# A change to a kernel

A Trainium2 kernel in raw Bass. Each change is traced through the code before it is run; then its result is given, and at the end why.

## The inputs

From the reference program:

~~~python
kernel_name = 'mk_adj_resnorm_d4_adj_r2_d7a6da'
~~~

The reference program's inputs, by name, type and shape:

~~~text
x: float32 [128, 64, 256]
adj: float32 [128, 64, 64]
nodemask: bool [128, 64]
L0_gnn_W_qkv: float32 [256, 1536]
L0_gnn_W_out: float32 [512, 256]
L0_gnn_b_out: float32 [256]
L1_gnn_W: float32 [256, 512]
L2_gnn_W1: float32 [512, 256]
L2_gnn_b1: float32 [512]
L2_gnn_gamma: float32 [512]
L2_gnn_beta: float32 [512]
L2_gnn_W2: float32 [256, 512]
L2_gnn_b2: float32 [256]
L3_gnn_Wqk: float32 [256, 256]
L3_gnn_bqk: float32 [256]
L3_gnn_Wl: float32 [256, 256]
L3_gnn_bl: float32 [256]
L3_gnn_Wr: float32 [256, 256]
L3_gnn_Wd: float32 [256, 1]
L3_gnn_bd: float32 [256]
~~~

## The kernel

This version passes the check below. Parts that the changes do not touch are left out, as marked.

~~~python
from contextlib import ExitStack
import concourse.bass as bass
from concourse import mybir
ALU = mybir.AluOpType
ACT = mybir.ActivationFunctionType
AX = mybir.AxisListType
F32 = mybir.dt.float32
F32R = mybir.dt.float32r
BF16 = mybir.dt.bfloat16
U8 = mybir.dt.uint8
P = 128
N = 64
D = 256
B = 128
H = 8
DH = 64
HID = 512
T = 4
GRP = B * N // (T * P)
TOK = T * P
C = D // P
HP = H // 2
HC = HID // P
# ... lines 24 to 55 stand in the diff
    ("D", "qk", 0), ("A", "mixmat", 0), ("B", "graph_b", 0), ("B", "agg", 0), ("B", "graph_c", 0), ("D", "qk", 1),
    ("B", "agg", 1), ("D", "y3", 0), ("A", "shift", 0), ("A", "shift", 1), ("D", "sim", 0), ("B", "scale1", 0),
    ("D", "y3", 1), ("A", "soft", 0), ("D", "y3", 2), ("D", "agg3", 0), ("D", "y3", 3), ("D", "agg3", 1),
    ("D", "agg3", 2), ("B", "spread", 0), ("B", "spread", 1), ("D", "agg3", 3), ("A", "soft", 1), ("B", "hid_lo", 0),
# ... lines 60 to 80 left out
SEQ = [[] for _ in range(8)]
# ... lines 82 to 89 left out
READ_OUT = {
    "mixmat": "mix_ready", "q": "q_ready", "k": "k_ready", "v": "v_ready", "pT": "pT_ready", "oT": "oT_lo",
    "out0": "sum0_ready", "turn1": "turn1_lo", "y1": "y1_ready", "agg": "agg_out",
    "cnt": "dsum", "sym": "g_ready", "gT": "gT_ready", "spread": "spread_lo",
    "up": "relu_ready", "stat": "msq_ready", "down": "down_ready", "hyper": "sum2_ready", "turn3": "turn3_lo",
# ... lines 95 to 101 stand in the diff
    "attn_ready": 4, "pT_ready": 4, "oT_hi": 4, "oT_lo": 4,
    "sum0_ready": 2, "stats0": 4, "mv0": 4, "var0": 2, "rstd0": 2, "x1_ready": 2,
    "turn1_hi": 2, "turn1_lo": 2, "y1_ready": 4, "agg_out": 2, "degA_ready": 1,
# ... lines 105 to 115 left out
def graph_layers(nc, x, x_t, adj, adj_t, adj_row0, mask_rows, wqkv, w_out, b_out, w_mean_t, w1_t, b1_c, gamma_c, beta_c, w2_t, b2,
                 wqk_t, bqk_c, wl_t, bl, wr_t, wd_r, bd_r, ident_c, ones3_c, mrow_c, out):
    with ExitStack() as ctx:
        def sb(name, shape, dt=F32):
            return ctx.enter_context(nc.sbuf_tensor(name, shape, dt))
        def split(name, shape):
# ... lines 122 to 171 left out
        adjB = sb("adjB", [P, T, P])
        deg = sb("deg", [P, T])
        degm = sb("degm", [P, T])
        rdeg = sb("rdeg", [P, T])
        degA = sb("degA", [P, T])
        gT = sb("gT", [P, T, P])
# ... lines 178 to 197 left out
        yb = r[:, C:2 * C, :].rearrange("p a (b d) -> p (a b) d", d=D)
        yw = sb("yw", [P, T, D])
# ... lines 200 to 203 left out
        sT = adjC
        yl = sb("yl", [P, T, D + 1])
        yr = sb("yr", [P, T, D])
        simeps = sb("simeps", [P, T])
        simrec = sb("simrec", [P, T])
        xl = [sb(f"x{i + 1}", [P, T, D]) for i in range(3)]
        xl.append(xl[2])
        stats = [sb(f"stats{i}", [P, T, 6]) for i in range(4)]
        mv = [sb(f"mv{i}", [P, T, 2]) for i in range(4)]
        var = [sb(f"var{i}", [P, T]) for i in range(5)]
        rstd = [sb(f"rstd{i}", [P, T]) for i in range(5)]
        def lent(ap, n, m):
            return ap.rearrange("p (c n) -> p c n", n=m)[:, 0:n, :]
        def flat(ap):
            return ap.rearrange("p t n -> p (t n)")
# ... lines 219 to 227 left out
        SEM = {n: ctx.enter_context(nc.semaphore(n)) for n in PER}
# ... lines 229 to 240 left out
        zero_ready = ctx.enter_context(nc.semaphore("zero_ready"))
        parted = ctx.enter_context(nc.semaphore("parted"))
        setup_dve = ctx.enter_context(nc.semaphore("setup_dve"))
# ... lines 244 to 249 stand in the diff
        def unit(k):
            return prob[:, k - k % 2:k - k % 2 + 2, :, k % 2, :]
        def rows_of(ap):
            return ap.rearrange("p t h n -> p (t h) n")
        def bank_of(fill, i):
            return bank[PLACE[(fill, i)][0]]
        def filled(fill, i, g, back=0):
            b, at = PLACE[(fill, i)]
            own = SEQ[b][at][2]
            ahead = [own - off + (at >= k) for k, (_, _, off) in enumerate(SEQ[b])]
            if not isinstance(g, int):
                return full[b], g * len(ahead) + (sum(ahead) - back * len(ahead))
            if g < back:
                return zero_ready, 6
            return full[b], sum(min(max(g - back + x, 0), GRP) for x in ahead)
        def emptied(fill, i, g):
            b, at = PLACE[(fill, i)]
            own, back = SEQ[b][at][2], 0
            while True:
                at, back = (at - 1, back) if at else (len(SEQ[b]) - 1, back + 1)
                f, j, off = SEQ[b][at]
                if not isinstance(g, int) or 0 <= g + own - off - back < GRP:
                    break
                if g + own - back < 0:
                    return zero_ready, 6
# ... lines 275 to 283 stand in the diff
            body(0, None, None, None)
            body(1, 0, None, None)
            body(2, 1, 0, None)
# ... lines 287 to 305 left out
        def _(sp):
            def load(n, a, b):
                if n is not None:
                    sp.wait_ge(*count("xT_lo", n, 2, 1))
                    for c in range(C):
                        sp.dma_start(xTin[:, c, :], xT_g[n][:, c, :]).then_inc(SEM["xT_in"], 16)
                if a is not None:
                    sp.wait_ge(*count("mask_rows", a, 2, 1))
                    apart(sp, a)
                    sp.dma_start(masks[:, :], mask_g[a]).then_inc(SEM["mask_in"], 16)
# ... lines 316 to 318 left out
                    sp.dma_start(adjA[:, :, :], adj_g[a]).then_inc(SEM["adjA_in"], 16)
                    sp.wait_ge(*count("sum0_ready", a, 2, 1))
                    sp.dma_start(xin[:, :, :], x_g[a]).then_inc(SEM["x_in"], 16)
# ... lines 322 to 371 left out
            sp.wait_ge(*count("out_done", GRP - 1, 32))
        @block.gpsimd
        def _(pool):
            pool.memset(adjB[:, :, :], 0.0).then_inc(zero_ready, 1)
# ... lines 376 to 380 left out
            pool.memset(yl[:, :, D:D + 1], 1.0).then_inc(zero_ready, 1)
            pool.wait_ge(zero_ready, 6)
            def residual(g, i):
                if isinstance(g, int) and g == 0:
                    pool.wait_ge(bias_in, 16 * 8)
                pool.wait_ge(*count("x_in", g, 16))
                pool.tensor_tensor(xin[:, :, :], xin[:, :, :],
                                   bout[:, :].rearrange("p (a d) -> p a d", a=1).broadcast_to([P, T, D]),
                                   ALU.add).then_inc(SEM["xb_ready"], 1)
            def inv_root(g, layer, name, lo, hi, k):
                pool.wait_ge(*count(f"mv{name}", g, hi))
                n = str(layer)
                apart(pool, g)
                pool.tensor_scalar(var[layer][:, lo:hi], mv[layer][:, lo:hi, 1], EPS_LN, None,
                                   ALU.add).then_inc(SEM[f"var{n}"], 1)
# ... lines 396 to 401 stand in the diff
                pool.tensor_tensor(bhT[:, :, :], hT0[:, :, :],
                                   be[:, :].rearrange("p (t a) -> p t a", a=1).broadcast_to([P, T, P]),
                                   ALU.mult).then_inc(SEM["bht_ready"], 1)
            def agg3(g, i):
                if i % 2:
                    inv_root(g, 3, "3", i - 1, i + 1, i // 2)
            def sqsum(g, i):
# ... lines 409 to 411 left out
                pool.tensor_tensor(r[:, 0, :], r[:, 0, :], r[:, i, :], ALU.add).then_inc(SEM["sqsum"], 1)
            def mean_h(g, i):
# ... lines 414 to 425 left out
            def gate_argument(g, i):
                pool.wait_ge(*count("sqsum", g, HC - 1))
                pool.tensor_tensor(gate[:, :, :], wd[:, :].rearrange("p (a d) -> p a d", a=1).broadcast_to([P, T, D]),
                                   deg[:, :].rearrange("p (t a) -> p t a", a=1).broadcast_to([P, T, D]),
                                   ALU.mult).then_inc(SEM["z_ready"], 1)
                pool.wait_ge(*count("z_ready", g, 1))
                pool.tensor_tensor(gate[:, :, :], gate[:, :, :],
                                   bd[:, :].rearrange("p (a d) -> p a d", a=1).broadcast_to([P, T, D]),
                                   ALU.add).then_inc(SEM["z_ready"], 1)
            def split_low(g, i):
                for c in range(C):
                    pool.wait_ge(*count("xT_hi", g, c + 1))
                    pool.tensor_tensor(xT[1][:, c, :], xTin[:, c, :], xT[0][:, c, :].bitcast(F32),
                                       ALU.subtract).then_inc(SEM["xT_lo"], 1)
# ... lines 440 to 460 left out
        def _(act):
# ... lines 462 to 475 left out
            def split(g, i):
# ... lines 477 to 484 left out
            def mixmat(g, i):
                act.wait_ge(*count("adjA_in", g, 16))
                act.activation(expA[:, :, :], adjA[:, :, :], ACT.Exp, scale=-1.0).then_inc(SEM["expA_ready"], 1)
            def val(g, i):
                act.wait_ge(*filled("v", i, g))
# ... lines 490 to 494 left out
            def shift(g, k):
                act.wait_ge(*count("shift_ready", g, k + 1))
                act.activation(rows_of(unit(k)), rows_of(unit(k)), ACT.Exp,
                               scale=float(DH) ** -0.5).then_inc(SEM["exp_ready"], 1)
            def pv(g, i):
                act.wait_ge(*filled("oT", i, g))
# ... lines 501 to 503 left out
            def graph_a(g, i):
                act.wait_ge(*count("edge_ready", g, 1))
                apart(act, g)
                act.wait_ge(*filled("sym", 0, g, 1))
                act.activation(flat(hTb[:, :, :]), flat(hT0[:, :, :]), ACT.Copy).then_inc(SEM["ht_ready"], 1)
            def y1(g, i):
                act.wait_ge(*filled("y1", i, g))
# ... lines 511 to 516 left out
                act.activation(yb[:, i, :], src[:, D:2 * D], ACT.Copy).then_inc(SEM["y1_ready"], 1)
            def up(g, i):
                if isinstance(g, int) and g == 0 and i == 0:
                    act.wait_ge(bias_in, 16 * 8)
                copy_out(g, "up", i, r[:, i, :], "relu_ready", ACT.Relu, bias=b1c[:, i:i + 1])
            def spread(g, h):
# ... lines 523 to 528 stand in the diff
                    apart(act, g)
                    act.wait_ge(*filled("qk", C - 1, g, 1))
                    apart(act, g)
                    act.wait_ge(*filled("y3", T - 1, g, 1))
                act.activation(hT[0][:, i, :], r[:, i, :], ACT.Copy).then_inc(SEM["hT_hi"], 1)
            def sq(g, i):
                act.wait_ge(*count("hT_lo", g, i + 1))
                act.activation(r[:, i, :], r[:, i, :], ACT.Square).then_inc(SEM["sq_ready"], 1)
            def mean_h(g, i):
                act.wait_ge(*filled("down", i, g))
                act.activation(mean2[:, i:i + 1], bank_of("down", i)[:, D:D + 1], ACT.Square,
                               scale=1.0 / HID).then_inc(SEM["mean2_ready"], 1)
            def hyper(g, i):
                act.wait_ge(*count("z_ready", g, 2))
                act.activation(gate[:, 2 * i:2 * i + 2, :], gate[:, 2 * i:2 * i + 2, :], ACT.Tanh,
                               scale=0.5).then_inc(SEM["gate_ready"], 1)
            def qk(g, i):
                copy_out(g, "qk", i, qkT[:, i, :], "qk_tanh", ACT.Tanh, scale=0.25, bias=bqk[:, i:i + 1])
            steps = {
# ... lines 548 to 550 left out
                "k": lambda g, i: copy_out(g, "k", i, kT[:, i, :], "k_ready"),
                "turnp": lambda g, i: copy_out(g, "pT", i, pT[:, i % 2].rearrange("p a n -> p (a n)"), "pT_ready"),
                "turn1": lambda g, i: copy_out(g, "turn1", i, x1T[0][:, i, :], "turn1_hi"),
# ... lines 554 to 559 stand in the diff
            }
            rounds(act, lambda n, a, b, d: run(ACT_ORDER, steps, n, a, b, d))
        @block.vector
        def _(dve):
# ... lines 564 to 584 left out
            def low_part(g, fill, i, lo, hi, name):
# ... lines 586 to 589 left out
                dve.tensor_tensor(lo, src, hi.bitcast(F32), ALU.subtract).then_inc(SEM[f"{name}_lo"], 1)
# ... lines 591 to 638 left out
            def pv(g, i):
# ... lines 640 to 650 left out
            def scale(g, layer, x, lo, hi, ready, k):
                n = str(layer)
                dve.wait_ge(*count(f"rstd{n}", g, k + 1))
                for t in range(lo, hi):
                    ins = dve.tensor_scalar(x[:, t, :], x[:, t, :], mv[layer][:, t, 0:1],
                                            rstd[layer][:, t:t + 1], ALU.subtract, ALU.mult)
                ins.then_inc(SEM[ready], 1)
            def mask(g, i):
# ... lines 659 to 663 left out
                dve.tensor_scalar(flat(mj[:, :, :]), masks[:, T * P:T * (P + N)], mcst[:, 0:1], None,
                                  ALU.max).then_inc(SEM["mask_rows"], 1)
                if isinstance(g, int) and g == 0:
                    other_weights(0)
            def mixmat(g, i):
                dve.wait_ge(*filled("mixmat", 0, g))
                src = bank_of("mixmat", 0)
                dve.wait_ge(*count("expA_ready", g, 1))
                dve.wait_ge(*count("adjA_in", g, 16))
                dve.tensor_reduce(degA[:, :], adjA[:, :, :], AX.X, ALU.add).then_inc(SEM["degA_ready"], 1)
                dve.tensor_tensor(mix[:, :, :], expA[:, :, :], adjA[:, :, :], ALU.add).then_inc(SEM["mix_sum"], 1)
# ... lines 675 to 680 left out
            def shift(g, k):
                fill = "s_odd" if k % 2 else "s_even"
                dve.wait_ge(*filled(fill, k // 2, g))
# ... lines 684 to 688 left out
            def soft(g, k):
                dve.wait_ge(*count("exp_ready", g, k + 1))
                dve.tensor_reduce(ssum[:, k, :], rows_of(unit(k)), AX.X, ALU.add).then_inc(SEM["sum_ready"], 1)
                dve.wait_ge(*count("sum_ready", g, k + 1))
                dve.reciprocal(srec[:, k, :], ssum[:, k, :]).then_inc(SEM["rsum_ready"], 1)
            def norm0(g, i):
                lo, hi = 2 * i, 2 * i + 2
                dve.wait_ge(*filled("out0", i, g))
                src = bank_of("out0", i)
                dve.wait_ge(*count("xb_ready", g, 1))
                ins = dve.tensor_tensor(flat(xl[0][:, lo:hi, :]), src[:, :], flat(xin[:, lo:hi, :]), ALU.add)
                ins.then_inc(SEM["sum0_ready"], 1)
# ... lines 701 to 707 stand in the diff
                dve.wait_ge(*count("adjB_in", g, 32))
                dve.wait_ge(*filled("gT", 0, g, 1))
                dve.tensor_scalar(hT0[:, :, :], adjB[:, :, :], 0.0, None, ALU.not_equal).then_inc(SEM["edge_ready"], 1)
# ... lines 711 to 715 left out
                dve.reciprocal(rdeg[:, :], degm[:, :]).then_inc(SEM["rdeg_ready"], 1)
                dve.wait_ge(*count("edge_ready", g, 1))
                dve.tensor_reduce(csum[:, :], hT0[:, :, :], AX.X, ALU.add).then_inc(SEM["csum"], 1)
# ... lines 719 to 722 left out
            def graph_b(g, i):
                dve.wait_ge(*filled("cnt", 0, g))
                src = bank_of("cnt", 0)
                dve.tensor_reduce(dsum[:, :], src[:, 0:3 * T].rearrange("p (t k) -> p t k", k=3), AX.X,
                                  ALU.add).then_inc(SEM["dsum"], 1)
# ... lines 728 to 737 left out
                dve.tensor_tensor(dn[:, :], drec[:, :], dpos[:, :], ALU.mult).then_inc(SEM["dn_ready"], 1)
            def graph_c(g, i):
                dve.wait_ge(*filled("sym", 0, g))
                src = bank_of("sym", 0)[:, :].rearrange("p (t n) -> p t n", t=T)
                dve.wait_ge(*count("dn_ready", g, 1))
                for h in range(2):
                    at = slice(h * N, (h + 1) * N)
                    ins = dve.tensor_tensor(gmat[at, :, at], src[at, :, at], wide(dn[at, :], N), ALU.mult)
# ... lines 746 to 757 stand in the diff
                apart(dve, g)
                dve.wait_ge(*count("x1_ready", g, 2))
                ins = dve.scalar_tensor_tensor(out=flat(xl[1][:, lo:hi, :]), in0=flat(xl[1][:, lo:hi, :]), scalar=0.0,
                                               in1=flat(xl[0][:, lo:hi, :]), op0=ALU.max, op1=ALU.add)
# ... lines 762 to 764 left out
            def spread(g, h):
                dve.wait_ge(*count("spread_hi", g, h + 1))
                dve.tensor_tensor(graph_of(spT[1], h), bank_of("spread", h)[:, :].rearrange("p (c t n) -> p c t n", c=C, t=T),
                                  graph_of(spT[0], h).bitcast(F32), ALU.subtract).then_inc(SEM["spread_lo"], 1)
# ... lines 769 to 772 left out
            def stat(g, i):
                dve.wait_ge(*filled("stat", 0, g))
                dve.tensor_scalar(msq[:, :], bank_of("stat", 0)[:, 0:T], 1.0 / HID, EPS_LN, ALU.mult,
                                  ALU.add).then_inc(SEM["msq_ready"], 1)
            def evict(g, i):
                dve.wait_ge(*count("rstd_h", g, i + 1))
                ins = dve.scalar_tensor_tensor(out=yw[:, i, :], in0=bank_of("down", i)[:, 0:D], scalar=rstd[4][:, i:i + 1],
                                               in1=tbc[:, :], op0=ALU.mult, op1=ALU.add)
                ins.then_inc(SEM["down_ready"], 1)
            def qk(g, i):
                dve.wait_ge(*count("qk_tanh", g, i + 1))
# ... lines 784 to 795 stand in the diff
            def gated(g, k):
                scale(g, 2, xl[2], 2 * k, 2 * k + 2, "x3_ready", k)
                dve.wait_ge(*count("x3_ready", g, k + 1))
                dve.wait_ge(*count("gate_ready", g, k + 1))
                dve.scalar_tensor_tensor(out=flat(xg[:, 2 * k:2 * k + 2, :]),
                                         in0=flat(gate[:, 2 * k:2 * k + 2, :]), scalar=1.0,
                                         in1=flat(xl[2][:, 2 * k:2 * k + 2, :]),
                                         op0=ALU.add, op1=ALU.mult).then_inc(SEM["xg_ready"], 1)
            def simi(g, i):
                dve.wait_ge(*filled("sim", 0, g))
                src = bank_of("sim", 0)[:, :].rearrange("p (t n) -> p t n", t=T)
                dve.wait_ge(*count("adjC_in", g, 32))
# ... lines 808 to 811 left out
            def y3(g, i):
                dve.wait_ge(*count("y3_hi", g, i + 1))
                dve.tensor_tensor(yr[:, i, :], bank_of("y3", i)[:, D:2 * D], blr[:, :], ALU.add).then_inc(SEM["y3_ready"], 1)
# ... lines 815 to 828 stand in the diff
                dve.wait_ge(*count("agg3_out", g, i + 1))
                ins = dve.scalar_tensor_tensor(out=flat(xl[3][:, lo:hi, :]), in0=flat(yr[:, lo:hi, :]), scalar=0.0,
                                               in1=flat(xl[2][:, lo:hi, :]), op0=ALU.max, op1=ALU.add)
# ... lines 832 to 834 left out
            steps = {
                "mask": mask, "mixmat": mixmat, "shift": shift, "soft": soft, "pv": pv, "norm0": norm0,
                "graph_a": graph_a, "graph_b": graph_b, "graph_c": graph_c, "agg": agg, "hyper": hyper,
# ... lines 838 to 844 stand in the diff
                "turn3": low_chunk(xgT, "turn3", "turn3"),
            }
            rounds(dve, lambda n, a, b, d: run(DVE_ORDER, steps, n, a, b, d))
        @block.tensor
        def _(pe):
            pe.wait_ge(setup_dve, 2)
            def product(out_ap, pairs, ready=(), fresh=True, last=True):
                for j, (l, rr) in enumerate(pairs):
                    if j >= len(pairs) - len(ready):
                        pe.wait_ge(*ready[j - len(pairs) + len(ready)])
# ... lines 855 to 862 left out
            def mixmat(g, i):
                pe.wait_ge(*count("mask_rows", g, 2))
                pe.wait_ge(*emptied("mixmat", 0, g))
# ... lines 866 to 892 left out
            def score(g, i):
# ... lines 894 to 901 left out
                for k in range(2):
                    for e in range(2):
                        rows = slice(e * N, e * N + 4)
# ... lines 905 to 919 left out
            def turnp(g, i):
# ... lines 921 to 929 left out
            def pv(g, i):
# ... lines 931 to 938 left out
                for k in range(2):
                    for pair in range(HP // 2):
                        for gr in range(2):
                            for odd in range(2):
                                p = 2 * pair + odd
                                col = (pair * 2 + k) * P + gr * N
                                for e in range(2):
                                    rows, to = slice(e * N, (e + 1) * N), (e + odd) % 2
# ... lines 947 to 951 left out
            def both(dst, lo):
                pe.matmul(dst[:, :], ones3[0:96, :], bias3[:, lo:lo + D].rearrange("p (a d) -> p a d", a=1)
                          .broadcast_to([96, 2, D]), start=True, stop=False, skip_group_check=True)
# ... lines 955 to 962 left out
            def out0(g, i):
# ... lines 964 to 967 left out
                two_tiles("out0", i, lambda t: [(tile_of(oT, p, t % 2), chunk(wo, p)) for p in range(HP)])
            def turned(name, g, i, src, ready, n):
                pe.wait_ge(*emptied(name, i, g))
                dst = bank_of(name, i)
                for t in range(T):
                    if i == 0 and t % (T // n) == 0:
                        pe.wait_ge(*count(ready, g, t * n // T + 1))
                    ins = pe.transpose(dst[:, t * P:(t + 1) * P], src[:, t, i * P:(i + 1) * P], ident[:, :])
                now_full(ins, name, i)
            def graph_b(g, i):
                pe.wait_ge(*count("ht_ready", g, 1))
                pe.wait_ge(*emptied("cnt", 0, g))
# ... lines 980 to 985 left out
            def graph_c(g, i):
                pe.wait_ge(*count("bht_ready", g, 1))
                pe.wait_ge(*emptied("sym", 0, g))
# ... lines 989 to 996 left out
            def graph_d(g, i):
                pe.wait_ge(*count("g_ready", g, 1))
                pe.wait_ge(*emptied("gT", 0, g))
# ... lines 1000 to 1003 left out
            def y1(g, i):
                if isinstance(g, int) and g == 0 and i == 0:
                    pe.wait_ge(weights_ready, 7)
                pe.wait_ge(*emptied("y1", i, g))
# ... lines 1008 to 1021 stand in the diff
                pe.wait_ge(*count("gT_ready", g, 1))
                for h in range(2):
                    pe.wait_ge(*emptied("spread", h, g))
                    apart(pe, g)
                ins = [None, None]
                for t in range(T):
                    if t % 2 == 0:
                        pe.wait_ge(*count("x2_ready", g, t // 2 + 1))
                        apart(pe, g)
                    for c in range(C):
                        for h in range(2):
                            rows = slice(h * N, (h + 1) * N)
# ... lines 1034 to 1038 left out
            def up(g, i):
                if isinstance(g, int) and g == 0 and i == 0:
                    pe.wait_ge(weights_ready, 9)
                pe.wait_ge(*emptied("up", i, g))
# ... lines 1043 to 1045 left out
            def down(g, i):
                pe.wait_ge(*emptied("down", i, g))
                now_full(product(bank_of("down", i)[:, 0:D + 2], [(tile_of(hT, c, i), chunk(w2, c)) for c in range(HC)],
                                 [count("hT_lo", g, c + 1) for c in range(HC)]), "down", i)
            def stat(g, i):
                pe.wait_ge(*count("sqsum", g, HC - 1))
                pe.wait_ge(*emptied("stat", 0, g))
                apart(pe, g)
                for t in range(T):
                    ins = pe.matmul(bank_of("stat", 0)[:, t:t + 1], r[:, 0, t * P:(t + 1) * P], one[:, 0:1],
# ... lines 1056 to 1069 stand in the diff
                now_full(product(dst[:, :], [(chunk(wqk, c, slice(i * P, (i + 1) * P)), chunk(xgT, c)) for c in range(C)],
                                 ready=[count("turn3_lo", g, c + 1) for c in range(C)]), "qk", i)
            def y3(g, i):
                pe.wait_ge(*count("turn3_lo", g, C))
                pe.wait_ge(*emptied("y3", i, g))
                now_full(product(bank_of("y3", i)[:, :], [(tile_of(xgT, c, i), [w[:, c::C, :] for w in wlr]) for c in range(C)]),
                         "y3", i)
            def simi(g, i):
                pe.wait_ge(*count("qk_ready", g, 2))
                pe.wait_ge(*emptied("sim", 0, g))
                dst = bank_of("sim", 0)
                apart(pe, g)
                for t in range(T):
                    for c in range(C):
                        for h in range(2):
                            at = slice(t * P + h * N, t * P + (h + 1) * N)
                            ins = pe.matmul(dst[h * N:(h + 1) * N, at], qkT[:, c, at], qkT[:, c, at], start=(c == 0),
# ... lines 1087 to 1097 stand in the diff
                "turn1": lambda g, i: turned("turn1", g, i, xl[0], "x1_ready", 2),
                "graph_b": graph_b, "graph_c": graph_c, "graph_d": graph_d, "y1": y1, "agg": agg,
                "spread": spread, "up": up,
                "down": down, "stat": stat, "hyper": hyper,
# ... lines 1102 to 1105 left out
def kernel(**inputs):
# ... lines 1107 to 1118 left out
    def twice(rows):
        both = _np.zeros((MR,) + rows.shape[1:], rows.dtype)
# ... lines 1121 to 1123 left out
    rows = _np.broadcast_to(m.reshape(1, GRP, T * P), (4, GRP, T * P))
# ... lines 1125 to 1146 left out
~~~

## The check

Each version is built for the chip and then run in the instruction-level simulator with its race detector on. The run must end, and the outputs must be finite and agree with the reference within bounds. A version can fail by a data race, a semaphore race, a deadlock, NaN or inf, wrong values, a read of memory that it has not written, or a refusal by the build. The simulator fills memory that was never written with NaN and refuses most reads of bytes that still belong to an earlier tile.

## Change 1, to the kernel above

~~~diff
--- before.py
+++ after.py
@@ -24,32 +24,35 @@
 NBIAS = D
 MR = N + 4
 EPS_LN = 1e-5
+SHIFTED = (0, 1)
+PARTS = [(slice(0, P), slice(0, P), 0), (slice(0, N), slice(N, P), 1), (slice(N, P), slice(0, N), 1)]
 MIX = 0.33
 BIG = 2.0 ** 120
 PE_ORDER = [
     ("A", "k", 1), ("B", "turn1", 0), ("B", "turn1", 1), ("A", "k", 2), ("D", "turn3", 0), ("D", "turn3", 1),
     ("A", "mixmat", 0), ("B", "y1", 0), ("D", "qk", 0), ("B", "y1", 1), ("B", "graph_b", 0), ("B", "y1", 2),
-    ("B", "agg", 0), ("B", "y1", 3), ("D", "qk", 1), ("B", "graph_c", 0), ("B", "agg", 1), ("A", "k", 3),
+    ("B", "y1", 3), ("D", "qk", 1), ("B", "graph_c", 0), ("B", "agg", 0), ("B", "agg", 1), ("A", "k", 3),
     ("D", "y3", 0), ("A", "score", 0), ("D", "sim", 0), ("A", "v", 0), ("D", "y3", 1), ("D", "y3", 2),
     ("D", "agg3", 0), ("D", "y3", 3), ("D", "agg3", 1), ("B", "graph_d", 0), ("A", "v", 1), ("D", "agg3", 2),
     ("D", "agg3", 3), ("B", "spread", 0), ("B", "spread", 1), ("A", "v", 2), ("B", "up", 0), ("B", "up", 1),
     ("B", "up", 2), ("B", "up", 3), ("A", "score", 1), ("A", "v", 3), ("B", "down", 0), ("B", "down", 1),
     ("B", "stat", 0), ("A", "turnp", 0), ("A", "turnp", 1), ("B", "down", 2), ("A", "pv", 0), ("B", "down", 3),
-    ("A", "out0", 0), ("A", "pv", 1), ("A", "turnp", 2), ("A", "turnp", 3), ("B", "hyper", 0), ("A", "pv", 2),
-    ("B", "hyper", 1), ("N", "k", 0), ("A", "pv", 3), ("N", "q", 0), ("A", "out0", 1), ("N", "q", 1), ("N", "q", 2),
-    ("N", "q", 3),
+    ("A", "out0", 0), ("A", "pv", 1), ("A", "turnp", 2), ("A", "turnp", 3), ("B", "hyper", 0), ("B", "hyper", 1),
+    ("A", "pv", 2), ("N", "k", 0), ("A", "pv", 3), ("N", "q", 0), ("A", "out0", 1), ("N", "q", 1),
+    ("N", "q", 2), ("N", "q", 3),
 ]
 ACT_ORDER = [
     ("A", "mixmat", 0), ("A", "k", 1), ("B", "turn1", 0), ("B", "turn1", 1), ("D", "turn3", 0), ("D", "turn3", 1),
     ("B", "graph_a", 0), ("B", "y1", 0), ("D", "qk", 0), ("A", "k", 2), ("B", "y1", 1), ("B", "y1", 2),
-    ("B", "y1", 3), ("D", "qk", 1), ("A", "k", 3), ("D", "y3", 0), ("D", "y3", 1), ("A", "shift", 0), ("D", "y3", 2),
-    ("A", "v", 0), ("D", "y3", 3), ("B", "graph_d", 0), ("A", "shift", 1), ("A", "v", 1), ("B", "spread", 0),
-    ("B", "spread", 1), ("A", "v", 2), ("B", "up", 0), ("B", "hid_hi", 0), ("B", "up", 1), ("B", "hid_hi", 1),
-    ("B", "up", 2), ("B", "sq", 0), ("B", "hid_hi", 2), ("B", "up", 3), ("B", "sq", 1), ("B", "hid_hi", 3),
-    ("B", "sq", 2), ("B", "sq", 3), ("B", "mean_h", 0), ("A", "shift", 2), ("B", "mean_h", 1), ("A", "shift", 3),
-    ("A", "turnp", 0), ("A", "turnp", 1), ("A", "v", 3), ("A", "pv", 0), ("A", "pv", 1), ("B", "mean_h", 2),
-    ("B", "mean_h", 3), ("N", "split", 0), ("A", "turnp", 2), ("A", "turnp", 3), ("A", "pv", 2), ("A", "pv", 3),
-    ("N", "k", 0), ("N", "q", 0), ("N", "q", 1), ("B", "hyper", 0), ("N", "q", 2), ("B", "hyper", 1), ("N", "q", 3),
+    ("B", "y1", 3), ("D", "qk", 1), ("A", "k", 3), ("D", "y3", 0), ("D", "y3", 1), ("A", "shift", 0),
+    ("D", "y3", 2), ("A", "v", 0), ("D", "y3", 3), ("B", "graph_d", 0), ("A", "shift", 1), ("A", "v", 1),
+    ("B", "scale1", 0), ("B", "spread", 0), ("B", "spread", 1), ("A", "v", 2), ("B", "up", 0), ("B", "hid_hi", 0),
+    ("B", "up", 1), ("B", "hid_hi", 1), ("B", "up", 2), ("B", "sq", 0), ("B", "hid_hi", 2), ("B", "up", 3),
+    ("B", "sq", 1), ("B", "hid_hi", 3), ("B", "sq", 2), ("B", "sq", 3), ("B", "mean_h", 0), ("A", "shift", 2),
+    ("B", "mean_h", 1), ("A", "shift", 3), ("A", "turnp", 0), ("A", "turnp", 1), ("A", "v", 3), ("A", "pv", 0),
+    ("A", "pv", 1), ("B", "mean_h", 2), ("B", "mean_h", 3), ("N", "split", 0), ("A", "turnp", 2), ("A", "turnp", 3),
+    ("A", "pv", 2), ("A", "pv", 3), ("N", "k", 0), ("N", "q", 0), ("N", "q", 1), ("B", "hyper", 0),
+    ("A", "scale0", 0), ("N", "q", 2), ("B", "hyper", 1), ("N", "q", 3), ("A", "scale0", 1),
 ]
 DVE_ORDER = [
     ("A", "mask", 0), ("B", "turn1", 0), ("B", "turn1", 1), ("D", "turn3", 0), ("D", "turn3", 1), ("B", "graph_a", 0),
@@ -95,7 +98,7 @@
     "qk": "qk_tanh", "y3": "y3_ready", "sim": "sim_ready", "agg3": "agg3_out",
 }
 PER = {
-    "xT_in": 32, "x_in": 16, "adjA_in": 16, "adjB_in": 32, "adjC_in": 32, "mask_in": 16, "out_done": 32, "xT_hi": 2, "xT_lo": 2, "mask_rows": 2,
+    "xT_in": 32, "x_in": 16, "mean_rstd0": 2, "offset0": 2, "mean_rstd1": 2, "offset1": 2, "adjA_in": 16, "adjB_in": 32, "adjC_in": 32, "mask_in": 16, "out_done": 32, "xT_hi": 2, "xT_lo": 2, "mask_rows": 2,
     "xb_ready": 1, "expA_ready": 1, "mix_sum": 1, "mix_ready": 1,
     "q_ready": 4, "k_ready": 4, "v_ready": 4,
     "max_ready": 4, "shift_ready": 4, "exp_ready": 4, "sum_ready": 4, "rsum_ready": 4, "prob_ready": 4,
@@ -244,6 +247,11 @@
         def count(sem, g, k, back=0):
             n = g * PER[sem] + (k - back * PER[sem])
             return (zero_ready, 6) if isinstance(n, int) and n <= 0 else (SEM[sem], n)
+        def quarter(h, odd=0):
+            to = (h + odd) % 2
+            return slice(h * N, (h + 1) * N), slice(to * N, (to + 1) * N)
+        def graph_of(ap, h):
+            return ap[:, :, :].rearrange("p c (t a n) -> p c t a n", a=2, n=N)[:, :, :, h, :]
         def apart(eng, g):
             if not isinstance(g, int):
                 eng.sem_inc(parted, 1)
@@ -275,9 +283,7 @@
             back += off - own
             if f in ("s_even", "s_odd"):
                 return count("shift_ready", g, 2 * j + 1 + (f == "s_odd"), back)
-            return count(READ_OUT[f], g, j + 1, back)
-        def graph_of(ap, h):
-            return ap[:, :, :].rearrange("p c (t a n) -> p c t a n", a=2, n=N)[:, :, :, h, :]
+            return count(READ_OUT[f], g, 2 if f in ("agg", "hyper") else j + 1, back)
         def now_full(ins, fill, i):
             ins.then_inc(full[PLACE[(fill, i)][0]], 1)
         def rounds(eng, body):
@@ -396,6 +402,15 @@
                 pool.wait_ge(*count(f"var{n}", g, k + 1))
                 pool.tensor_tensor(rstd[layer][:, lo:hi], var[layer][:, lo:hi], negh[:, lo:hi],
                                    ALU.pow).then_inc(SEM[f"rstd{n}"], 1)
+                if layer in SHIFTED:
+                    pool.wait_ge(*count(f"rstd{n}", g, k + 1))
+                    apart(pool, g)
+                    pool.tensor_tensor(mv[layer][:, lo:hi, 0], mv[layer][:, lo:hi, 0], rstd[layer][:, lo:hi],
+                                       ALU.mult).then_inc(SEM[f"mean_rstd{n}"], 1)
+                    pool.wait_ge(*count(f"mean_rstd{n}", g, k + 1))
+                    apart(pool, g)
+                    pool.tensor_scalar(var[layer][:, lo:hi], mv[layer][:, lo:hi, 0], -1.0, None,
+                                       ALU.mult).then_inc(SEM[f"offset{n}"], 1)
             def graph_b(g, i):
                 pool.wait_ge(*count("be_ready", g, 1))
                 pool.wait_ge(*filled("cnt", 0, g))
@@ -523,6 +538,12 @@
                 act.wait_ge(*filled("spread", h, g))
                 act.activation(graph_of(spT[0], h), bank_of("spread", h)[:, :].rearrange("p (c t n) -> p c t n", c=C, t=T),
                                ACT.Copy).then_inc(SEM["spread_hi"], 1)
+            def scale(g, layer, x, lo, hi, ready, k):
+                act.wait_ge(*count(f"offset{layer}", g, k + 1))
+                for t in range(lo, hi):
+                    ins = act.activation(x[:, t, :], x[:, t, :], ACT.Identity, bias=var[layer][:, t:t + 1],
+                                         scale=rstd[layer][:, t:t + 1])
+                ins.then_inc(SEM[ready], 1)
             def hid_hi(g, i):
                 act.wait_ge(*count("relu_ready", g, i + 1))
                 if i == C:
@@ -554,6 +575,8 @@
                 "y1": y1,
                 "graph_d": lambda g, i: copy_out(g, "gT", 0, flat(gT[:, :, :]), "gT_ready"),
                 "spread": spread,
+                "scale0": lambda g, i: scale(g, 0, xl[0], 2 * i, 2 * i + 2, "x1_ready", i),
+                "scale1": lambda g, i: [scale(g, 1, xl[1], 2 * k, 2 * k + 2, "x2_ready", k) for k in range(2)],
                 "hid_hi": hid_hi, "sq": sq, "mean_h": mean_h,
                 "turn3": lambda g, i: copy_out(g, "turn3", i, xgT[0][:, i, :], "turn3_hi"),
                 "y3": lambda g, i: copy_out(g, "y3", i, yl[:, i, 0:D], "y3_hi", part=slice(0, D)),
@@ -701,7 +724,6 @@
                 dve.wait_ge(*count("sum0_ready", g, i + 1))
                 norm(g, 0, xl[0], lo, hi)
             def scale0(g, i):
-                scale(g, 0, xl[0], 2 * i, 2 * i + 2, "x1_ready", i)
                 if isinstance(g, int) and g == 0 and i == 1:
                     other_weights(3)
             def graph_a(g, i):
@@ -746,12 +768,13 @@
                 ins.then_inc(SEM["g_ready"], 1)
             def agg(g, i):
                 lo, hi = 2 * i, 2 * i + 2
-                dve.wait_ge(*filled("agg", i, g))
-                src = bank_of("agg", i)
+                for odd in range(2):
+                    dve.wait_ge(*filled("agg", odd, g))
+                    apart(dve, g)
                 dve.wait_ge(*count("rdeg_ready", g, 1))
-                for k in range(2):
-                    ins = dve.scalar_tensor_tensor(out=xl[1][:, lo + k, :], in0=src[:, k * D:(k + 1) * D],
-                                                   scalar=rdeg[:, lo + k:lo + k + 1], in1=xl[1][:, lo + k, :],
+                for rows, frm, odd in PARTS:
+                    ins = dve.scalar_tensor_tensor(out=xl[1][rows, lo + odd, :], in0=bank_of("agg", odd)[frm, i * D:(i + 1) * D],
+                                                   scalar=rdeg[rows, lo + odd:lo + odd + 1], in1=xl[1][rows, lo + odd, :],
                                                    op0=ALU.mult, op1=ALU.add)
                 ins.then_inc(SEM["agg_out"], 1)
                 dve.wait_ge(*count("agg_out", g, i + 1))
@@ -784,12 +807,14 @@
                 dve.tensor_scalar(qkT[:, i, :], qkT[:, i, :], 1.0, None, ALU.add).then_inc(SEM["qk_ready"], 1)
             def hyper(g, i):
                 lo, hi = 2 * i, 2 * i + 2
-                dve.wait_ge(*filled("hyper", i, g))
-                src = bank_of("hyper", i)
+                for odd in range(2):
+                    dve.wait_ge(*filled("hyper", odd, g))
+                    apart(dve, g)
                 dve.wait_ge(*count("x2_ready", g, 2))
                 dve.wait_ge(*count("out_done", g, 32, 1))
-                ins = dve.scalar_tensor_tensor(out=flat(xl[2][:, lo:hi, :]), in0=flat(xl[1][:, lo:hi, :]), scalar=2.0,
-                                               in1=src[:, :], op0=ALU.mult, op1=ALU.add)
+                for rows, frm, odd in PARTS:
+                    ins = dve.scalar_tensor_tensor(out=xl[2][rows, lo + odd, :], in0=xl[1][rows, lo + odd, :], scalar=2.0,
+                                                   in1=bank_of("hyper", odd)[frm, i * D:(i + 1) * D], op0=ALU.mult, op1=ALU.add)
                 ins.then_inc(SEM["sum2_ready"], 1)
                 dve.wait_ge(*count("sum2_ready", g, i + 1))
                 norm(g, 2, xl[2], lo, hi)
@@ -815,14 +840,19 @@
             def agg3(g, i):
                 dve.wait_ge(*filled("agg3", i, g))
                 src = bank_of("agg3", i)
-                dve.tensor_scalar(simeps[:, i:i + 1], src[:, D:D + 1], 64e-6, None, ALU.add).then_inc(SEM["simeps"], 1)
+                parts = [x for x in PARTS if x[2] == i % 2]
+                for rows, frm, odd in parts:
+                    ins = dve.tensor_scalar(simeps[rows, i:i + 1], src[frm, D:D + 1], 64e-6, None, ALU.add)
+                ins.then_inc(SEM["simeps"], 1)
                 dve.wait_ge(*count("simeps", g, i + 1))
                 dve.reciprocal(simrec[:, i:i + 1], simeps[:, i:i + 1]).then_inc(SEM["simrec"], 1)
                 dve.wait_ge(*count("simrec", g, i + 1))
                 apart(dve, g)
                 dve.wait_ge(*count("y3_ready", g, i + 1))
-                dve.scalar_tensor_tensor(out=yr[:, i, :], in0=src[:, 0:D], scalar=simrec[:, i:i + 1], in1=yr[:, i, :],
-                                         op0=ALU.mult, op1=ALU.add).then_inc(SEM["agg3_out"], 1)
+                for rows, frm, odd in parts:
+                    ins = dve.scalar_tensor_tensor(out=yr[rows, i, :], in0=src[frm, 0:D], scalar=simrec[rows, i:i + 1],
+                                                   in1=yr[rows, i, :], op0=ALU.mult, op1=ALU.add)
+                ins.then_inc(SEM["agg3_out"], 1)
                 if i % 2 == 0:
                     return
                 lo, hi = i - 1, i + 1
@@ -838,7 +868,6 @@
                 "hid_lo": hid_lo, "stat": stat, "evict": evict,
                 "qk": qk, "y3": y3, "sim": simi, "agg3": agg3, "gated": gated,
                 "scale0": scale0,
-                "scale1": lambda g, i: [scale(g, 1, xl[1], 2 * k, 2 * k + 2, "x2_ready", k) for k in range(2)],
                 "scale3": lambda g, i: [scale(g, 3, xl[3], 2 * k, 2 * k + 2, "x4_ready", k) for k in range(2)],
                 "turn1": low_chunk(x1T, "turn1", "turn1"),
                 "spread": spread,
@@ -1008,14 +1037,23 @@
                 now_full(product(bank_of("y1", i)[:, :], [(tile_of(x1T, c, i), [w[:, c::C, :] for w in wm]) for c in range(C)],
                                  [count("turn1_lo", g, c + 1) for c in range(C)]), "y1", i)
             def agg(g, i):
-                pe.wait_ge(*count("y1_ready", g, 2 * i + 2))
-                pe.wait_ge(*emptied("agg", i, g))
-                dst = bank_of("agg", i)
-                apart(pe, g)
+                if i:
+                    return
                 pe.wait_ge(*count("adjB_in", g, 32))
+                for odd in range(2):
+                    pe.wait_ge(*emptied("agg", odd, g))
+                    apart(pe, g)
+                ins = [None, None]
                 for k in range(2):
-                    ins = pe.matmul(dst[:, k * D:(k + 1) * D], adjB[:, 2 * i + k, :], yb[:, 2 * i + k, :], start=True, stop=True)
-                now_full(ins, "agg", i)
+                    pe.wait_ge(*count("y1_ready", g, 2 * k + 2))
+                    apart(pe, g)
+                    for h in range(2):
+                        for odd in range(2):
+                            rows, to = quarter(h, odd)
+                            ins[odd] = pe.matmul(bank_of("agg", odd)[to, k * D:(k + 1) * D], adjB[rows, 2 * k + odd, rows],
+                                                 yb[rows, 2 * k + odd, :], start=True, stop=True, skip_group_check=True)
+                for odd in range(2):
+                    now_full(ins[odd], "agg", odd)
             def spread(g, i):
                 if i:
                     return
@@ -1056,14 +1094,22 @@
                                     start=True, stop=True)
                 now_full(ins, "stat", 0)
             def hyper(g, i):
-                pe.wait_ge(*count("down_ready", g, 2 * i + 2))
-                pe.wait_ge(*emptied("hyper", i, g))
-                dst = bank_of("hyper", i)
-                both(dst, 0)
+                if i:
+                    return
+                for odd in range(2):
+                    pe.wait_ge(*emptied("hyper", odd, g))
+                    both(bank_of("hyper", odd), 0)
+                ins = [None, None]
                 for k in range(2):
-                    ins = pe.matmul(dst[:, k * D:(k + 1) * D], gT[:, 2 * i + k, :], yw[:, 2 * i + k, :], start=False,
-                                    stop=(k == 1), skip_group_check=True)
-                now_full(ins, "hyper", i)
+                    pe.wait_ge(*count("down_ready", g, 2 * k + 2))
+                    apart(pe, g)
+                    for h in range(2):
+                        for odd in range(2):
+                            rows, to = quarter(h, odd)
+                            ins[odd] = pe.matmul(bank_of("hyper", odd)[to, k * D:(k + 1) * D], gT[rows, 2 * k + odd, rows],
+                                                 yw[rows, 2 * k + odd, :], start=False, stop=(k == 1), skip_group_check=True)
+                for odd in range(2):
+                    now_full(ins[odd], "hyper", odd)
             def qk(g, i):
                 pe.wait_ge(*emptied("qk", i, g))
                 dst = bank_of("qk", i)
@@ -1087,11 +1133,22 @@
                                             stop=(c == C - 1), skip_group_check=True)
                 now_full(ins, "sim", 0)
             def agg3(g, i):
+                if i % 2:
+                    return
                 pe.wait_ge(*count("sim_ready", g, 1))
-                pe.wait_ge(*count("y3_ready", g, i + 1))
+                pe.wait_ge(*count("y3_ready", g, i + 2))
                 apart(pe, g)
-                pe.wait_ge(*emptied("agg3", i, g))
-                now_full(pe.matmul(bank_of("agg3", i)[:, 0:D + 1], sT[:, i, :], yl[:, i, :], start=True, stop=True), "agg3", i)
+                for odd in range(2):
+                    pe.wait_ge(*emptied("agg3", i + odd, g))
+                    apart(pe, g)
+                ins = [None, None]
+                for h in range(2):
+                    for odd in range(2):
+                        rows, to = quarter(h, odd)
+                        ins[odd] = pe.matmul(bank_of("agg3", i + odd)[to, 0:D + 1], sT[rows, i + odd, rows], yl[rows, i + odd, :],
+                                             start=True, stop=True, skip_group_check=True)
+                for odd in range(2):
+                    now_full(ins[odd], "agg3", i + odd)
             steps = {
                 "mixmat": mixmat, "q": lambda g, i: proj("q", wq, g, i), "k": lambda g, i: proj("k", wk, g, i),
                 "v": val, "score": score, "turnp": turnp, "pv": pv, "out0": out0,
~~~

### Trace

1. Hunks in order.
- Constants: `SHIFTED`, `PARTS`. `PE_ORDER`: `agg 0` moves behind `y1 3`, `qk 1`, `graph_c`; `hyper 1` moves in front of `pv 2`. `ACT_ORDER`: gains `scale1`, `scale0 0`, `scale0 1`.
- `PER`: four semaphores, 2 each. `quarter` added, `graph_of` moved. `emptied`: `agg` and `hyper` banks are free at count 2.
- Pool `inv_root`: for layers 0 and 1, `mv[..,0]` becomes mean·rstd and `var` becomes its negative.
- ACT: new `scale`. DVE: `scale0` loses its arithmetic, and `scale1` leaves `steps`.
- DVE `agg`, `hyper`, `agg3`: read through `PARTS`. PE `agg`, `hyper`, `agg3`: 64×64 quarters, two banks a step.

2. Are all names defined before use? `quarter` and `graph_of` stand before `apart`, in the enclosing function, ahead of every engine block. `SEM` is built from `PER`, so the four new semaphores exist. `agg`, `hyper` and `agg3` remain keys of the PE steps. `DVE_ORDER` still shows `("B", "scale1", 0)`, while DVE `steps` no longer has that key. Whether this raises depends on `run`, which lies in left-out lines. That place stays open; the printed lines show no lookup.

3. Quarter arithmetic. `quarter(0,0)`: rows 0:64 to 0:64. `quarter(0,1)`: rows 0:64 to 64:128. `quarter(1,0)`: 64:128 to 64:128. `quarter(1,1)`: 64:128 to 0:64. In `agg`, k=0 uses tiles 0 and 1, k=1 uses tiles 2 and 3, at columns `k*D`. DVE `agg(g, i)` writes `xl[1][rows, lo + odd, :]` from bank `odd`, columns `i*D`, so tile 2i+odd agrees with 2k+odd. For odd=1 the result of rows 0:64 sits at 64:128, and `PARTS` reads `frm` N:P into rows 0:N. All 128 rows of both tiles are covered. `hyper` has the same indexing. `agg3` takes tile i+odd from bank `agg3 i+odd`, and DVE filters `x[2] == i % 2`: one full part for even i, two halves for odd.

4. Is anything lost by reading only diagonal blocks? `adjB` is zeroed by `pool.memset(adjB...)`. `gmat` is written by `gmat[at, :, at]`, and `sim` multiplies only blocks `dst[h*N:(h+1)*N, at]`. Two graphs share each tile, so diagonal blocks carry the product. The setup of `sT`'s other blocks is left out, but they are no longer read here.

5. PSUM bits. In `agg`, the k=1 quarter with `start=True` clears bits over its bank × quadrants. The Trainium skill's PSUM page says that only bits are cleared, not data. No later quarter accumulates on k=0 columns, so k=0 data stays. In `hyper`, `both` writes all columns and partitions with `start=True`, setting the bits, and the quarters with `start=False` add. Its bias is added once per bank: 512 columns, both tiles.

6. Can two row tiles collide in a bank? The four quarters of one k write bank 0 quadrants 0-1, bank 1 quadrants 2-3, bank 0 quadrants 2-3, bank 1 quadrants 0-1. For a given bank and quadrant, the row tile is always the same: bank 0 quadrants 0-1 come from row 0, bank 1 quadrants 0-1 from row 64. The PSUM page measured the error for different row tiles in one bank × quadrant, which this pattern avoids. It also quotes a broader vendor rule about one bank. `sim` already uses row-0 and row-64 tiles in one bank, on different quadrants, in the version that passes. `both` before the quarters uses rows 0:96 and overlaps them, so the same row groups serialise.

7. DVE operand legality. `in0` of the `agg` call is PSUM at `frm`, while `in1`, the scalar and the output start at `rows`. Only one tensor input is in PSUM. SBUF `in1` and scalar start together, so the different-quadrant hang does not arise. Starts are 0 or 64. `hyper` swaps the operands' roles with the same starts.

8. Filling and emptying. `now_full` now fires for both banks after all quarters. PE matmuls complete in order, so the last quarter per bank covers its predecessors. DVE waits on both `filled` counts. Each bank is read by two DVE steps, and `2 if f in ("agg", "hyper")` waits for the second. For `agg3` each bank has one reader, and j+1 still fits.

9. Is there a cycle at `agg`? PE `agg 0` needs `y1_ready` 2, then 4; ACT has `y1` 3 without any DVE `agg` in front. Between, PE passes `qk 1` and `graph_c`; the latter needs `bht_ready` from Pool, fed by DVE `graph_a`, which precedes DVE `agg 0`. What frees `agg 1`'s bank? If it were `sym`, the wait would be `g_ready` from DVE `graph_c`, behind DVE `agg 0`, and a cycle would follow. `PLACE` is left out, so this is not shown either way.

10. Is there one at `hyper` or `agg3`? PE `hyper 0` now needs `down_ready` 4 before `pv 2`. `evict 3` needs `rstd_h`, from Pool `mean_h` 3, fed by ACT `mean_h` 3, which follows ACT `pv 1`; PE `pv 1` stands earlier. The DVE order of `evict 3` against `pv 2` is left out. PE `agg3(0)` needs `y3_ready` 2; DVE `y3 1` precedes `agg3 0`. It comes before PE `y3 3`, so `agg3 1`'s bank must not have `y3 3` as predecessor: again left out. PE `agg3(2)` needs `y3_ready` 4, and DVE `y3 3` precedes `agg3 1`.

11. `inv_root` chain. `pow` reads `var`; the wait on `rstd` precedes the product into `mv`; the wait on `mean_rstd` precedes `var = -mean*rstd`. Counts are k+1 with `PER` 2, matching the two calls the old `scale` waited for. ACT computes rstd·x − mean·rstd, equal to the old formula. Scale and bias are [128,1] pointers, which the ScalarE page allows.

12. Reuse of `xl[0]`, `mv[0]`, `var[0]` in the next group, now that DVE no longer waits on `rstd0`. DVE `agg(g)` has `dve.wait_ge(*count("x1_ready", g, 2))`, and stands early in the round, whereas `norm0` of group g+1 depends on `out0` late in it. `x1_ready` follows ACT's reads, which follow Pool's writes, so the overwrite is ordered. For layer 1, DVE `hyper` waits on `x2_ready` 2 before the next group's `agg`. PE `turn1` waits on `x1_ready` per half, `spread` on `x2_ready`.

13. ACT position. `scale1` waits for `offset1`, fed by DVE `agg 1` through Pool, and stands before `spread`. `scale0 0` needs `out0 0`, early on PE; `scale0 1` closes the round, after `q 3`, whose PE fill follows `out0 1`. No printed line makes these wait on a later ACT step.

14. Weighing. No printed data fault was found. Open places are the leftover `scale1` entry and the bank predecessors, where a build error or a deadlock is possible but unshown. The riskiest new access is ACT's in-place write of `xl[0]`, closed by DVE's `x1_ready` wait. The forecast is that it passes, with deadlock as the main alternative.

Verdict before the run: it passes the check (chance of passing: 66 in 100).

### Result

The version passed the check.

## Why change 1 passed

A near version deadlocked:

~~~text
DeadlockException: Deadlock detected!
simulate(): machine quiescent with 23 timeline(s) still parked — deadlock:
  core 0 I-1950: parked on SemWait { wait: SyncWait { sync_type: semaphore, id: 203, ant_name: Some("bank5_full"), wait_mode: sem_ge_imm, wait_value: Some(2), wait_reg: None }, receive_overhead_ns: 11 }
  core 0 I-297: parked on SemWait { wait: SyncWait { sync_type: semaphore, id: 156, ant_name: Some("mv1"), wait_mode: sem_ge_imm, wait_value: Some(2), wait_reg: None }, receive_overhead_ns: 35 }
[cut]
~~~

From that version to this one (the hunks that bear on the fault; 10 others are left out):

~~~diff
--- before.py
+++ after.py
@@ -31,5 +32,5 @@
     ("A", "k", 1), ("B", "turn1", 0), ("B", "turn1", 1), ("A", "k", 2), ("D", "turn3", 0), ("D", "turn3", 1),
     ("A", "mixmat", 0), ("B", "y1", 0), ("D", "qk", 0), ("B", "y1", 1), ("B", "graph_b", 0), ("B", "y1", 2),
-    ("B", "agg", 0), ("B", "y1", 3), ("D", "qk", 1), ("B", "graph_c", 0), ("B", "agg", 1), ("A", "k", 3),
+    ("B", "y1", 3), ("D", "qk", 1), ("B", "graph_c", 0), ("B", "agg", 0), ("B", "agg", 1), ("A", "k", 3),
     ("D", "y3", 0), ("A", "score", 0), ("D", "sim", 0), ("A", "v", 0), ("D", "y3", 1), ("D", "y3", 2),
     ("D", "agg3", 0), ("D", "y3", 3), ("D", "agg3", 1), ("B", "graph_d", 0), ("A", "v", 1), ("D", "agg3", 2),
~~~

The place most likely to break is the new PE `agg`. One call now does both halves: its k=1 trip executes `pe.wait_ge(*count("y1_ready", g, 2 * k + 2))`, which is 4 for group 0. `y1_ready` rises once per ACT `y1` step, and ACT `y1` 3 needs the PE fill of `("B", "y1", 3)`. PE runs its list in order, so that entry must precede `("B", "agg", 0)`. Here it does: `("B", "y1", 3), ("D", "qk", 1), ("B", "graph_c", 0), ("B", "agg", 0)`.

The near version kept `("B", "agg", 0), ("B", "y1", 3)`. There PE could see at most 3 on `y1_ready`, so the wait for 4 could not be met: its fill was queued behind the step itself. The message fits: the `mv1` wait for 2 is the first layer-1 wait of Pool's `inv_root`, fed by the normalisation after DVE `agg`, which never got its banks. The `bank5_full` wait for 2 is likely DVE `agg` itself, a consumer of fills stuck on PE; the bank map is not printed and the message does not name the pair. The rule comes from the code: an in-order list must place every producer that runs in the same round before a step that waits for all of them. The other differing lines, such as the move of the scaling to ACT, were not run apart from this one.

The trace in hindsight. The forecast was right. Step 9 came closest: it states that `agg 0` needs `y1_ready` 4 and checks ACT's order, but never says that PE's own `y1 3` must stand in front; only step 1 records the move. Step 14 named ACT's in-place write as riskiest instead.

Step 13 is false in "`scale0 0` needs `out0 0`, early on PE": `out0 0` is entry 49 of 62 in `PE_ORDER`. Its conclusion survives, since ACT places `scale0 0` near its end.

Step 6 is also false where it says that `sim` already uses row-0 and row-64 tiles. Both operands of its matmul are `qkT[:, c, at]`, which span all 128 partitions, so only the output partitions `dst[h * N:(h + 1) * N, at]` change. These are two column tiles, and `sim` is no precedent for the new row tiles. The step's own count, that each bank and quadrant has one row tile, stands without it.

Steps 2, 9 and 10 left doubts on unseen lines. The pass settles that the leftover `scale1` entry of `DVE_ORDER` does no harm, and that the unseen bank order closes no cycle in the simulator. Step 6's row-tile question on a chip remains not run.

To carry over. When one step of an in-order engine list is merged to do the work of two, list every count it now waits for and check that, for each producer that runs in the same round, its entry on that same engine stands earlier in the list.
